# Layer-1 attention: the row-minimum pre-pass of the looped head groups, re-cut from whole query-tile units into per-bank chunks

A Trainium2 kernel in raw Bass, reviewed for correctness before it was run.

## The reference

~~~python
import numpy as np
import jax
import jax.numpy as jnp
def _softmax(x, axis=-1):
    return jax.nn.softmax(x, axis=axis)
def _gelu(x):
    return jax.nn.gelu(x, approximate=True)
def _silu(x):
    return jax.nn.silu(x)
def _sigmoid(x):
    return jax.nn.sigmoid(x)
def _layernorm(x, axis=-1, eps=1e-05):
    m = jnp.mean(x, axis=axis, keepdims=True)
    v = jnp.var(x, axis=axis, keepdims=True)
    return (x - m) / jnp.sqrt(v + eps)
def _scatter_add(tgt, idx, src, axis=0):
    return tgt.at[idx].add(src)
def _segment_sum(src, seg, n):
    return jax.ops.segment_sum(src, seg, n)
kernel_name = 'mk_prb_d2_jaxref_r8_f3d73e'
def setup_inputs(seed: int=0):
    np.random.seed(seed)
    _w = jnp.asarray
    def _L0_attn_setup():
        import jax, jax.numpy as jnp
        import numpy as np
        B, T, DM = (2, 512, 256)
        H, HKV, HD, CHUNK = (16, 4, 128, 128)
        N_REP = H // HKV
        def _chunked_attention(q, k, v):
            b, h, tq, d = q.shape
            tk = k.shape[2]
            n_chunks = tk // CHUNK
            scale = 1.0 / np.sqrt(d).astype(np.float32)
            k_chunks = k.reshape(b, h, n_chunks, CHUNK, d).transpose(2, 0, 1, 3, 4)
            v_chunks = v.reshape(b, h, n_chunks, CHUNK, d).transpose(2, 0, 1, 3, 4)
            starts = (jnp.arange(n_chunks) * CHUNK).astype(jnp.int32)
            q_pos = jnp.arange(tq)[:, None]
            def step(carry, xs):
                m, s, o = carry
                kc, vc, st = xs
                scores = scale * jnp.einsum('bhqd,bhkd->bhqk', q, kc)
                k_pos = st + jnp.arange(CHUNK)[None, :]
                mask = k_pos > q_pos
                scores = jnp.where(mask[None, None], -jnp.inf, scores)
                chunk_max = scores.max(axis=-1)
                new_max = jnp.maximum(m, chunk_max)
                exp_new = jnp.exp(scores - new_max[..., None])
                chunk_sum = exp_new.sum(axis=-1)
                scale_prev = jnp.exp(m - new_max)
                new_sum = scale_prev * s + chunk_sum
                new_out = scale_prev[..., None] * o + jnp.einsum('bhqk,bhkd->bhqd', exp_new, vc)
                return ((new_max, new_sum, new_out), None)
            init = (jnp.full((b, h, tq), -jnp.inf, jnp.float32), jnp.zeros((b, h, tq), jnp.float32), jnp.zeros((b, h, tq, d), jnp.float32))
            (m, s, o), _ = jax.lax.scan(step, init, (k_chunks, v_chunks, starts))
            return o / s[..., None]
        key = jax.random.key(seed)
        ks = jax.random.split(key, 5)
        s = 0.02
        return {'x': jax.random.normal(ks[0], (B, T, DM), jnp.float32), 'wq': jax.random.normal(ks[1], (DM, H * HD), jnp.float32) * s, 'wk': jax.random.normal(ks[2], (DM, HKV * HD), jnp.float32) * s, 'wv': jax.random.normal(ks[3], (DM, HKV * HD), jnp.float32) * s, 'wo': jax.random.normal(ks[4], (H * HD, DM), jnp.float32) * s}
    _L0_attn_in = _L0_attn_setup()
    def _L0_ffn_setup():
        import jax, jax.numpy as jnp
        import numpy as np
        HIDDEN = 256
        INTER = 688
        LUT_SIZE = 16
        def _ghost_linear(x, idx, lut):
            w = lut[idx]
            return jnp.einsum('bsh,oh->bso', x, w)
        key = jax.random.key(seed)
        k_x, k_lut, k_g, k_u, k_d = jax.random.split(key, 5)
        x = jax.random.normal(k_x, (2, 512, HIDDEN), dtype=jnp.float32)
        lut = jax.random.normal(k_lut, (LUT_SIZE,), dtype=jnp.float32) * 0.02
        gate_idx = jax.random.randint(k_g, (INTER, HIDDEN), 0, LUT_SIZE, dtype=jnp.int32)
        up_idx = jax.random.randint(k_u, (INTER, HIDDEN), 0, LUT_SIZE, dtype=jnp.int32)
        down_idx = jax.random.randint(k_d, (HIDDEN, INTER), 0, LUT_SIZE, dtype=jnp.int32)
        return {'x': x, 'lut': lut, 'gate_idx': gate_idx, 'up_idx': up_idx, 'down_idx': down_idx}
    _L0_ffn_in = _L0_ffn_setup()
    def _L1_attn_setup():
        import jax, jax.numpy as jnp
        import numpy as np
        D_MODEL = 256
        NUM_HEADS = 16
        D_HEAD = D_MODEL // NUM_HEADS
        key = jax.random.key(seed)
        kx, kq, kk, kv, ko = jax.random.split(key, 5)
        std = np.sqrt(2.0 / (D_MODEL + D_MODEL)).astype(np.float32)
        def tn(k):
            return std * jax.random.truncated_normal(k, -3.0, 3.0, (D_MODEL, D_MODEL), dtype=jnp.float32)
        return {'x': jax.random.normal(kx, (4, 256, D_MODEL), dtype=jnp.float32), 'w_q': tn(kq), 'w_k': tn(kk), 'w_v': tn(kv), 'w_o': tn(ko)}
    _L1_attn_in = _L1_attn_setup()
    def _L1_ffn_setup():
        import jax, jax.numpy as jnp
        import numpy as np
        B, S, H, I, E, NS, TOPK = (2, 128, 256, 176, 8, 1, 2)
        SCALE = 1.0
        key = jax.random.key(seed)
        ks = jax.random.split(key, 8)
        init = lambda k, shp: jax.random.normal(k, shp, dtype=jnp.float32) * 0.02
        return dict(x=jax.random.normal(ks[0], (B, S, H), dtype=jnp.float32), router_w=init(ks[1], (E, H)), shared_gate=init(ks[2], (I, H)), shared_up=init(ks[3], (I, H)), shared_down=init(ks[4], (H, I)), w_gate=init(ks[5], (E, I, H)), w_up=init(ks[6], (E, I, H)), w_down=init(ks[7], (E, H, I)))
    _L1_ffn_in = _L1_ffn_setup()
    _d = {'L0_attn_x': _L0_attn_in['x'], 'L0_attn_wq': _L0_attn_in['wq'], 'L0_attn_wk': _L0_attn_in['wk'], 'L0_attn_wv': _L0_attn_in['wv'], 'L0_attn_wo': _L0_attn_in['wo'], 'L0_ffn_lut': _L0_ffn_in['lut'], 'L0_ffn_gate_idx': _L0_ffn_in['gate_idx'], 'L0_ffn_up_idx': _L0_ffn_in['up_idx'], 'L0_ffn_down_idx': _L0_ffn_in['down_idx'], 'L1_attn_w_q': _L1_attn_in['w_q'], 'L1_attn_w_k': _L1_attn_in['w_k'], 'L1_attn_w_v': _L1_attn_in['w_v'], 'L1_attn_w_o': _L1_attn_in['w_o'], 'L1_ffn_router_w': _L1_ffn_in['router_w'], 'L1_ffn_shared_gate': _L1_ffn_in['shared_gate'], 'L1_ffn_shared_up': _L1_ffn_in['shared_up'], 'L1_ffn_shared_down': _L1_ffn_in['shared_down'], 'L1_ffn_w_gate': _L1_ffn_in['w_gate'], 'L1_ffn_w_up': _L1_ffn_in['w_up'], 'L1_ffn_w_down': _L1_ffn_in['w_down']}
    _x0 = _d['L0_attn_x']
    _d['L0_attn_x'] = jax.random.normal(jax.random.fold_in(jax.random.key(seed), 1), (1, 1024, 256), dtype=_x0.dtype)
    del _x0
    return _d
def reference(L0_attn_x, L0_attn_wq, L0_attn_wk, L0_attn_wv, L0_attn_wo, L0_ffn_lut, L0_ffn_gate_idx, L0_ffn_up_idx, L0_ffn_down_idx, L1_attn_w_q, L1_attn_w_k, L1_attn_w_v, L1_attn_w_o, L1_ffn_router_w, L1_ffn_shared_gate, L1_ffn_shared_up, L1_ffn_shared_down, L1_ffn_w_gate, L1_ffn_w_up, L1_ffn_w_down):
    def _L0_attn_ref(x, wq, wk, wv, wo):
        import jax, jax.numpy as jnp
        import numpy as np
        B, T, DM = (2, 512, 256)
        H, HKV, HD, CHUNK = (16, 4, 128, 128)
        N_REP = H // HKV
        def _chunked_attention(q, k, v):
            b, h, tq, d = q.shape
            tk = k.shape[2]
            n_chunks = tk // CHUNK
            scale = 1.0 / np.sqrt(d).astype(np.float32)
            k_chunks = k.reshape(b, h, n_chunks, CHUNK, d).transpose(2, 0, 1, 3, 4)
            v_chunks = v.reshape(b, h, n_chunks, CHUNK, d).transpose(2, 0, 1, 3, 4)
            starts = (jnp.arange(n_chunks) * CHUNK).astype(jnp.int32)
            q_pos = jnp.arange(tq)[:, None]
            def step(carry, xs):
                m, s, o = carry
                kc, vc, st = xs
                scores = scale * jnp.einsum('bhqd,bhkd->bhqk', q, kc)
                k_pos = st + jnp.arange(CHUNK)[None, :]
                mask = k_pos > q_pos
                scores = jnp.where(mask[None, None], -jnp.inf, scores)
                chunk_max = scores.max(axis=-1)
                new_max = jnp.maximum(m, chunk_max)
                exp_new = jnp.exp(scores - new_max[..., None])
                chunk_sum = exp_new.sum(axis=-1)
                scale_prev = jnp.exp(m - new_max)
                new_sum = scale_prev * s + chunk_sum
                new_out = scale_prev[..., None] * o + jnp.einsum('bhqk,bhkd->bhqd', exp_new, vc)
                return ((new_max, new_sum, new_out), None)
            init = (jnp.full((b, h, tq), -jnp.inf, jnp.float32), jnp.zeros((b, h, tq), jnp.float32), jnp.zeros((b, h, tq, d), jnp.float32))
            (m, s, o), _ = jax.lax.scan(step, init, (k_chunks, v_chunks, starts))
            return o / s[..., None]
        b, t, _ = x.shape
        q = (x @ wq).reshape(b, t, H, HD)
        k = (x @ wk).reshape(b, t, HKV, HD)
        v = (x @ wv).reshape(b, t, HKV, HD)
        k = jnp.repeat(k, N_REP, axis=2)
        v = jnp.repeat(v, N_REP, axis=2)
        q = q.transpose(0, 2, 1, 3)
        k = k.transpose(0, 2, 1, 3)
        v = v.transpose(0, 2, 1, 3)
        out = _chunked_attention(q, k, v)
        out = out.transpose(0, 2, 1, 3).reshape(b, t, H * HD)
        return out @ wo
    def _L0_ffn_ref(x, lut, gate_idx, up_idx, down_idx):
        import jax, jax.numpy as jnp
        import numpy as np
        HIDDEN = 256
        INTER = 688
        LUT_SIZE = 16
        def _ghost_linear(x, idx, lut):
            w = lut[idx]
            return jnp.einsum('bsh,oh->bso', x, w)
        gate = _ghost_linear(x, gate_idx, lut)
        up = _ghost_linear(x, up_idx, lut)
        h = jax.nn.silu(gate) * up
        return _ghost_linear(h, down_idx, lut)
    def _L1_attn_ref(x, w_q, w_k, w_v, w_o):
        import jax, jax.numpy as jnp
        import numpy as np
        D_MODEL = 256
        NUM_HEADS = 16
        D_HEAD = D_MODEL // NUM_HEADS
        b, s, _ = x.shape
        def split_heads(t):
            return t.reshape(b, s, NUM_HEADS, D_HEAD).transpose(0, 2, 1, 3)
        q = split_heads(x @ w_q)
        k = split_heads(x @ w_k)
        v = split_heads(x @ w_v)
        scale = 1.0 / np.sqrt(D_HEAD).astype(np.float32)
        scores = jnp.einsum('bhqd,bhkd->bhqk', q, k) * scale
        causal = jnp.tril(jnp.ones((s, s), dtype=bool))
        scores = jnp.where(causal, scores, -jnp.inf)
        probs = jax.nn.softmax(scores, axis=-1)
        attn = jnp.einsum('bhqk,bhkd->bhqd', probs, v)
        attn = attn.transpose(0, 2, 1, 3).reshape(b, s, D_MODEL)
        return attn @ w_o
    def _L1_ffn_ref(x, router_w, shared_gate, shared_up, shared_down, w_gate, w_up, w_down):
        import jax, jax.numpy as jnp
        import numpy as np
        B, S, H, I, E, NS, TOPK = (2, 128, 256, 176, 8, 1, 2)
        SCALE = 1.0
        Bs, Ss, Hs = x.shape
        flat = x.reshape(-1, Hs)
        N = flat.shape[0]
        g = flat @ shared_gate.T
        u = flat @ shared_up.T
        shared_out = jax.nn.sigmoid(g) * u @ shared_down.T
        logits = flat @ router_w.T
        weights = jax.nn.softmax(logits, axis=-1)
        top_w, top_idx = jax.lax.top_k(weights, TOPK)
        top_w = top_w * SCALE
        comb = jnp.zeros_like(weights).at[jnp.arange(N)[:, None], top_idx].add(top_w)
        xb = flat.astype(jnp.bfloat16)
        wg = w_gate.astype(jnp.bfloat16)
        wu = w_up.astype(jnp.bfloat16)
        wd = w_down.astype(jnp.bfloat16)
        ge = jnp.einsum('nh,eih->nei', xb, wg)
        ue = jnp.einsum('nh,eih->nei', xb, wu)
        he = jax.nn.sigmoid(ge) * ue
        de = jnp.einsum('nei,ehi->neh', he, wd)
        routed = (comb.astype(jnp.bfloat16)[:, :, None] * de).astype(jnp.float32).sum(axis=1)
        return x + shared_out.reshape(Bs, Ss, Hs) + routed.reshape(Bs, Ss, Hs)
    x = L0_attn_x
    xn = _layernorm(x, axis=-1)
    x = x + _L0_attn_ref(xn, L0_attn_wq, L0_attn_wk, L0_attn_wv, L0_attn_wo) + _L0_ffn_ref(xn, L0_ffn_lut, L0_ffn_gate_idx, L0_ffn_up_idx, L0_ffn_down_idx)
    xn = _layernorm(x, axis=-1)
    x = x + _L1_attn_ref(xn, L1_attn_w_q, L1_attn_w_k, L1_attn_w_v, L1_attn_w_o) + _L1_ffn_ref(xn, L1_ffn_router_w, L1_ffn_shared_gate, L1_ffn_shared_up, L1_ffn_shared_down, L1_ffn_w_gate, L1_ffn_w_up, L1_ffn_w_down)
    return x
_drawn_inputs = setup_inputs
def setup_inputs(seed=0):
    import zlib
    import numpy as np
    out = dict(_drawn_inputs(seed))
    spreads = {}
    factors = {'L0_attn_wq': 8.0,
     'L0_attn_wk': 8.0,
     'L1_ffn_router_w': 8.0,
     'L1_ffn_shared_gate': 47.91,
     'L1_ffn_w_gate': 8.0,
     'L1_ffn_w_up': 8.0,
     'L1_ffn_w_down': 8.0,
     'L1_ffn_shared_up': 3.432,
     'L1_ffn_shared_down': 3.432}
    for name, (base, spread) in spreads.items():
        noise = np.random.default_rng([zlib.crc32(name.encode()), seed]).standard_normal(out[name].shape)
        drawn = base * np.exp(spread * noise) if base else spread * noise
        out[name] = jnp.asarray(drawn.astype(out[name].dtype))
    for name, factor in factors.items():
        out[name] = (out[name] * factor).astype(out[name].dtype)
    return out
~~~

## The kernel before

This version passed the check below.

Parts that the change does not touch are left out, as marked.

~~~python
from contextlib import ExitStack
import concourse.bass as bass
from concourse import mybir
ALU = mybir.AluOpType
ACT = mybir.ActivationFunctionType
F32 = mybir.dt.float32
F32R = mybir.dt.float32r
BF16 = mybir.dt.bfloat16
I32 = mybir.dt.int32
U32 = mybir.dt.uint32
AX_X = mybir.AxisListType.X
P = 128
T = 1024
D = 256
TT = T // P
KT = D // P
BANK = 512
HALVES = T // BANK
EPS = 1e-5
HD0 = 128
G = 4
HG = 4
QKV = (HG + 2) * HD0
SCALE0 = float(HD0) ** -0.5
BLOCKS = TT * (TT + 1) // 2
ENTRIES = BLOCKS + TT
# ... lines 27 to 29 left out
LUT = 16
WCOLS = IT0 * P * KT
PIECE = 3 * WCOLS // G
# ... lines 33 to 36 left out
TERMS = ("HH", "HM", "MH", "HL", "LH", "MM")
SPLIT = 3
KS = len(TERMS) * HD1
ITEMS = HG * TT
E = 8
INTER1 = 176
REST1 = INTER1 - P
XT = E + E // 2
REST_AT = P // 2
BIG = 3.0e38
def causal_width(i):
    return (i + 1) * P
def key_chunks(i):
    w = causal_width(i)
    return [(c, min(BANK, w - c)) for c in range(0, w, BANK)]
# ... lines 52 to 55 left out
SCORES = [(i, h) for i in range(TT) for h in range(0, HG, heads_at_once(i))]
SCORE_NO = {key: n for n, key in enumerate(SCORES)}
SLOTS = len(SCORES) + TT
PROJECT_AT = (23, 24, 24, 25, 26, 26, 27, 28, 28, 29, 29, 29)
LOOK_UPS = "001111111111111111111111222220"
O_AFTER = 2
# ... lines 62 to 86 left out
STEPS = attention_steps()
ENTRY_NO = {(s[1], s[2]): n for n, s in enumerate([s for s in STEPS if s[0] == "T"])}
BLOCK_NO = {(s[1], s[2]): n for n, s in enumerate([s for s in STEPS if s[0] == "V"])}
ENTRY_AT = {n: key for key, n in ENTRY_NO.items()}
FIRST_ENTRY = [ENTRY_AT[min(n for n, key in ENTRY_AT.items() if key[0] == u)] for u in range(TT)]
def is_block(key):
    return key[1] <= key[0]
def two_layers(nc, x, wqkv0, wo0, lut, idx0, w1, router, shared, wg1, wu1, wd1, pick, out):
    ctx = ExitStack()
    with ctx:
        def sem(name):
            return ctx.enter_context(nc.semaphore(name))
        SIZE = {F32: 4, F32R: 4, I32: 4, U32: 4, BF16: 2}
# ... lines 100 to 109 left out
        ps = ctx.enter_context(nc.psum_tensor("ps", [P, 8, BANK], F32))
        T_BANK, O_BANK, Y_BANK = 4, 6, 7
        keep = Region(-(-nc.sbuf_base // 32) * 32)
        acc = keep.tile("acc", [P, TT, D], F32)
        xn = keep.tile("xn", [P, TT, D], F32)
        xh = keep.tile("xh", [P, KT, T], F32R)
        xl = keep.tile("xl", [P, KT, T], F32R)
        ident = keep.tile("ident", [P, P], F32)
        identb = keep.tile("identb", [P, P], BF16)
        maskb = keep.tile("maskb", [P, P], BF16)
        maskt = keep.tile("maskt", [P, P], BF16)
        stats = keep.tile("stats", [P, TT, 6], F32)
        mv = keep.tile("mv", [P, TT, 2], F32)
        ln = keep.tile("ln", [P, 6, TT], F32)
        iota_i = keep.tile("iota_i", [P, TT, E], I32)
        lut_sb = keep.tile("lut_sb", [P, LUT], F32)
        nmin = keep.tile("nmin", [P, 2, HG], F32)
        ssum = keep.tile("ssum", [P, 2, HG], F32)
        rsum = keep.tile("rsum", [P, 2, HG], F32)
        looked = Region(keep.at)
        w0 = looked.tile("w0", [P, 3 * WCOLS], F32)
        parted = Region(keep.at)
        part_q = {c: parted.tile("part_q" + c, [P, KT, T], BF16) for c in "HML"}
        part_k = {c: parted.tile("part_k" + c, [P, KT, T], BF16) for c in "HML"}
        staged = Region(keep.at)
        w1_st = staged.tile("w1_st", [P, KT, 4 * D], F32)
        sh_st = staged.tile("sh_st", [P, 3, 2 * D], F32)
        rest_at = max(looked.at, parted.at, staged.at)
        ra = Region(rest_at)
        kh = ra.tile("kh", [P, T], F32R)
        kl = ra.tile("kl", [P, T], F32R)
        vh = ra.tile("vh", [P, TT, P], F32R)
        vl = ra.tile("vl", [P, TT, P], F32R)
        qh = ra.tile("qh", [P, HG, T], F32R)
        ql = ra.tile("ql", [P, HG, T], F32R)
        wq_st = ra.tile("wq_st", [P, KT, QKV], F32)
        wq_h = ra.tile("wq_h", [P, KT, QKV], F32R)
        wq_l = ra.tile("wq_l", [P, KT, QKV], F32R)
        wo_st = ra.tile("wo_st", [P, HG, D], F32)
        wo_h = ra.tile("wo_h", [P, HG, D], F32R)
        wo_l = ra.tile("wo_l", [P, HG, D], F32R)
        prob = ra.tile("prob", [P, 2, HG, T], F32)
        PT_RING = 3
        pth = ra.tile("pth", [P, PT_RING, BANK], F32R)
        ptl = ra.tile("ptl", [P, PT_RING, BANK], F32R)
        rbc = ra.tile("rbc", [P, BANK], F32)
        on = ra.tile("on", [P, BANK], F32)
        oh = ra.tile("oh", [P, 2, BANK], F32R)
        ol = ra.tile("ol", [P, 2, BANK], F32R)
        idx_st = ra.tile("idx_st", [P, PIECE], I32)
        idxb = ra.tile("idxb", [P, PIECE], BF16)
        hit = ra.tile("hit", [P, 2, PIECE // 2], BF16)
        rm = Region(rest_at)
        hid0h = rm.tile("hid0h", [P, IT0, BANK], F32R)
        hid0l = rm.tile("hid0l", [P, IT0, BANK], F32R)
        act0 = rm.tile("act0", [P, 2, BANK], F32)
        hid0 = rm.tile("hid0", [P, 2, BANK], F32)
        assert rm.at - rest_at >= 4 * T * SIZE[F32]
        w0h = rm.tile("w0h", [P, 3 * WCOLS], F32R)
        w0l = rm.tile("w0l", [P, 3 * WCOLS], F32R)
        rl = Region(rm.at)
        w1o_h = rl.tile("w1o_h", [P, KT, D], F32R)
        w1o_l = rl.tile("w1o_l", [P, KT, D], F32R)
        xg = rl.tile("xg", [P, KT, XT * P], BF16)
        xu = rl.tile("xu", [P, KT, XT * P], BF16)
        xd = rl.tile("xd", [P, XT, D], BF16)
        sel = rl.tile("sel", [E, XT * P], BF16)
        rt_st = rl.tile("rt_st", [P, KT, E], F32)
        rt_h = rl.tile("rt_h", [P, KT, E], F32R)
        rt_l = rl.tile("rt_l", [P, KT, E], F32R)
        hidden = Region(rl.at)
        w1_h = rl.tile("w1_h", [P, KT, 3 * D], F32R)
        w1_l = rl.tile("w1_l", [P, KT, 3 * D], F32R)
        xhid = hidden.tile("xhid", [P, XT, BANK], BF16)
# ... lines 184 to 186 left out
        qs = rs.tile("qs", [KS + SPLIT, H1, T], BF16)
        ks = rs.tile("ks", [KS + SPLIT, H1, T], BF16)
        assert rs.at <= rm.at
        xb = behind.tile("xb", [P, KT, T], BF16)
        rout = behind.tile("rout", [P, 8, TT * E], F32)
        top_i = behind.tile("top_i", [P, TT, E], U32)
        comb = behind.tile("comb", [P, TT, E], BF16)
        iota8 = behind.tile("iota8", [P, TT, E], F32)
        moe = Region(behind.at)
        sh_h = moe.tile("sh_h", [P, 3, 2 * D], F32R)
        sh_l = moe.tile("sh_l", [P, 3, 2 * D], F32R)
        hid1h = moe.tile("hid1h", [P, 2 * HALVES, BANK], F32R)
        hid1l = moe.tile("hid1l", [P, 2 * HALVES, BANK], F32R)
        routed = Region(moe.at)
        diff = Region(moe.at).tile("diff", [P, 2, BANK], F32)
        act1 = moe.tile("act1", [P, 2, BANK], F32)
        hid1 = moe.tile("hid1", [P, 2, BANK], F32)
        xact = routed.tile("xact", [P, 2, BANK], BF16)
        xraw = routed.tile("xraw", [P, 2, BANK], BF16)
        xw = routed.tile("xw", [P, 2, BANK], BF16)
        combt = routed.tile("combt", [E, T], BF16)
        a1 = Region(behind.at)
        PT1_RING = 4
        pt1 = a1.tile("pt1", [P, PT1_RING, T], F32)
        r1 = Region(keep.at)
        vg = r1.tile("vg", [P, TT, HG, 32], F32)
        att = r1.tile("att", [P, TT, D], F32)
        ot = r1.tile("ot", [P, T], F32)
        rows = r1.tile("rows", [SPLIT * HG, T], BF16)
        low = r1.tile("low", [P, 3, ITEMS], F32)
        lowb = r1.tile("lowb", [P, TT, SPLIT, HG], BF16)
        rden = r1.tile("rden", [P, TT, HG], F32)
        assert r1.at <= rest_at
        v1 = xn
        for r in (ra, rm, rl, behind, moe, a1):
            assert r.at <= nc.sbuf_usable_end, (r.at, nc.sbuf_usable_end)
        s_x, s_wq, s_wo = sem("s_x"), sem("s_wq"), sem("s_wo")
        s_const, s_wsplit, s_wosplit = sem("s_const"), sem("s_wsplit"), sem("s_wosplit")
        s_pool = sem("s_pool")
        s_dve = sem("s_dve")
        s_var, s_sd, s_xn = sem("s_var"), sem("s_sd"), sem("s_xn")
        s_xt, s_xth, s_xtl = sem("s_xt"), sem("s_xth"), sem("s_xtl")
        pj, pj_h, pj_l = sem("pj"), sem("pj_h"), sem("pj_l")
        sc, nm, ex, rc = sem("sc"), sem("nm"), sem("ex"), sem("rc")
        tr, tr_h, tr_l, tr_r = sem("tr"), sem("tr_h"), sem("tr_l"), sem("tr_r")
        pvb, onorm, osplit = sem("pvb"), sem("onorm"), sem("osplit")
        yp, ya = sem("yp"), sem("ya")
        s_out = sem("s_out")
        s_lut, s_idx, s_idxb, s_piece = sem("s_lut"), sem("s_idx"), sem("s_idxb"), sem("s_piece")
        w0_h, w0_l = sem("w0_h"), sem("w0_l")
        m0_gu, m0_act, m0_hid, m0_h, m0_l, m0_y, m0_add = (sem("m0_" + n) for n in ("gu", "act", "hid", "h", "l", "y", "add"))
        s_w1, s_sh, s_rt, s_xw, s_w1split, s_shsplit, s_rtsplit = (
            sem(n) for n in ("s_w1", "s_sh", "s_rt", "s_xw", "s_w1split", "s_shsplit", "s_rtsplit"))
        s_xb, s_res = sem("s_xb"), sem("s_res")
        p1, p1_h, p1_diff, p1_mid, p1_parts, s_stack = (
            sem(n) for n in ("p1", "p1_h", "p1_diff", "p1_mid", "p1_parts", "s_stack"))
        s_lg, s_lgx, s_e8, s_comb = (sem(n) for n in ("s_lg", "s_lgx", "s_e8", "s_comb"))
        sh_gu, sh_act, sh_hid, sh_hh, sh_hl, sh_y, sh_add = (sem("sh_" + n) for n in ("gu", "act", "hid", "hh", "hl", "y", "add"))
        x_gu, x_act, x_raw, x_wp, x_w, x_hid, x_y, x_add = (
            sem("x_" + n) for n in ("gu", "act", "raw", "wp", "w", "hid", "y", "add"))
        s_ct, s_combt = sem("s_ct"), sem("s_combt")
        a_sc, a_min, a_low, a_t, a_row, a_dma = (sem("a_" + n) for n in ("sc", "min", "low", "t", "row", "dma"))
        b_s, b_e, b_v, b_o, b_t, b_att = (sem("b_" + n) for n in ("s", "e", "v", "o", "t", "att"))
        s_vz, s_vg, s_ones, s_scratch = sem("s_vz"), sem("s_vg"), sem("s_ones"), sem("s_scratch")
        s_at, s_ath, s_atl, f_y, f_add = (sem(n) for n in ("s_at", "s_ath", "s_atl", "f_y", "f_add"))
        block = ctx.enter_context(nc.Block())
        scratch = nc.dram_tensor("scratch", (2, SPLIT, D, T), BF16, kind="Internal").ap()
        STACK_DMAS = 2 * len(TERMS)
        PJ = 12
        CHUNKS = [("k", 0), ("k", 1)] + [("q", h, c) for c in range(2) for h in range(HG)] + [("v", 0), ("v", 1)]
        def steps(more):
            kept = [st for st in STEPS if more or st[0] != "P" or st[1] in (0, 2, 4, 6)]
            return [("W", st[1] // 2) if st[0] == "P" and not more else st for st in kept]
        def f32(ap):
            return ap.bitcast(F32)
        def half_cols(half):
            return slice(half * BANK, (half + 1) * BANK)
        KEY_ORDER = [b for j in range(TT // 2) for b in (j, TT - 1 - j)]
        def key_block(n):
            return KEY_ORDER[n % TT]
        def query_width(n):
            return (TT - key_block(n)) * P
        ROWS_AT = ITEMS - TT + 3
        def pace():
            item = [query_width(n) + P for n in range(1, ITEMS - TT)]
            unit = [causal_width(n // HG) + BANK for n in range(ITEMS)]
            begun = [0]
            for n in range(len(item)):
                done = sum(item[:n + 1]) / sum(item)
                begun.append(sum(sum(unit[:k + 1]) <= done * sum(unit) + 1 for k in range(ITEMS)))
            return begun + [ITEMS] * (ITEMS - len(begun))
        BEGUN = pace()
        def units_beside(n):
            return range(BEGUN[n - 1] if n else 0, BEGUN[n])
        def unit_bank(n):
            return A_BANK + (n % 2 if n < WIDE else 0)
        def low_rows():
            return ps[0:SPLIT * HG, A_BANK, :].bitcast(BF16)
        WIDE = next(i for i in range(TT) if causal_width(i) > BANK) * HG
        PER_HALF = [list(range(WIDE // HALVES * half, WIDE // HALVES * (half + 1)))
                    + list(range(WIDE + (ITEMS - WIDE) // HALVES * half, WIDE + (ITEMS - WIDE) // HALVES * (half + 1)))
                    for half in range(HALVES)]
        FIRST_PASS = [n for half in PER_HALF for n in half]
        BESIDE_HIDDEN = len(PER_HALF[0]) - (ITEMS - WIDE) // HALVES
        BESIDE_DOWN = (ITEMS - WIDE) // (TT // 2)
        def first_bank(k):
            return 6 + k % 2 if FIRST_PASS[k] < WIDE else 2 * (k % 2)
        def beside_hidden(half, it):
            at = half * len(PER_HALF[0])
            return range(at + BESIDE_HIDDEN * it // XT, at + BESIDE_HIDDEN * (it + 1) // XT)
        def beside_down(pair):
            at = (pair // 2 + 1) * BESIDE_HIDDEN + pair * BESIDE_DOWN
            return range(at, at + BESIDE_DOWN)
        O1_BANK, A_BANK = 4, 6
        def softmax_end(u):
            return SCORE_NO[(u, HG - heads_at_once(u))] + 1
        def unit_scores(i, h):
            s = 2 * (SCORE_NO[(i, h)] % 2)
            n = heads_at_once(i)
            return ps[:, s:s + 2, :].rearrange("p b n -> p (b n)")[:, 0:n * score_stride(i)].rearrange(
                "p (h k) -> p h k", h=n)[:, :, 0:causal_width(i)]
        def score_slot(h, w):
            return ps[:, 2 * (h % 2):2 * (h % 2) + 2, :].rearrange("p b n -> p (b n)")[:, 0:w]
        def pair_cols(t):
            return ps[:, 6 + t % 4 // 2, t % 2 * D:(t % 2 + 1) * D]
        def rows0(it):
            return P if it < IT0 - 1 else LAST0
        def rows1(it):
            return P if it == 0 else REST1
        CHUNKS1 = [(s, mt, half) for s in "qk" for mt in range(KT) for half in range(HALVES)] + [
            ("v", t, t + 1) for t in range(0, TT, 2)]
# ... lines 318 to 361 left out
        def _(pool):
            pool.memset(ident[:], 0.0).then_inc(s_pool, 1)
            pool.memset(identb[:], 0.0).then_inc(s_pool, 1)
            pool.memset(maskb[:], 0.0).then_inc(s_pool, 1)
            pool.memset(maskt[:], 0.0).then_inc(s_pool, 1)
            pool.memset(w0[:], 0.0).then_inc(s_pool, 1)
# ... lines 368 to 390 left out
            def unit_split(g, u):
# ... lines 392 to 397 left out
                pool.tensor_tensor(ol[:, u % 2, :], on[:], f32(oh[:, u % 2, :]), ALU.subtract).then_inc(osplit, 1)
            def group(g, last):
                split_wo(g)
                for u in range(TT):
# ... lines 402 to 426 left out
            pool.wait_ge(m0_y, TT // 2)
            pool.memset(ks[KS:KS + SPLIT, :, :], 1.0).then_inc(s_ones, 1)
            pool.wait_ge(s_ones, 1)
            pool.wait_ge(s_scratch, 16 * 2 * KT * SPLIT)
# ... lines 431 to 434 left out
        def _(act):
# ... lines 436 to 459 left out
            def large_weights(n):
                cols = slice(n * WCOLS // 2, (n + 1) * WCOLS // 2)
                act.activation(w0h[:, cols], w0[:, cols], ACT.Copy).then_inc(w0_h, 1)
            def group(g, more):
                for st in steps(more):
                    if st[0] == "P":
                        projected(g + 1, st[1])
                    elif st[0] == "W":
                        act.wait_ge(ex, G * len(SCORES))
                        large_weights(st[1])
                    elif st[0] == "E":
                        _, i, h0 = st
                        act.wait_ge(nm, g * len(SCORES) + SCORE_NO[(i, h0)] + 1)
                        if i >= 2:
                            act.wait_ge(tr, g * ENTRIES + ENTRY_NO[(i - 2, i - 2)] + 1)
# ... lines 475 to 501 left out
            for n in range(4, 6):
                large_weights(n)
            def hidden_parts(n, ready, large, hidden_, r, signal, it):
                act.wait_ge(ready, n + 1)
                act.activation(large[0:r, it, :], hidden_[0:r, n % 2, :], ACT.Copy).then_inc(signal, 1)
            for n in range(HALVES * IT0):
# ... lines 508 to 556 left out
            def exponential(g, n):
                w = query_width(n)
                act.wait_ge(b_s, g * ITEMS + n + 1)
                act.activation(pt1[:, n % PT1_RING, 0:w], score_slot(n, w), ACT.Exp, scale=-1.0).then_inc(b_e, 1)
            def group1(g, more):
                for n in range(1, ITEMS):
                    if n >= PT1_RING:
                        act.wait_ge(b_v, g * ITEMS + n - PT1_RING + 1)
                    exponential(g, n)
                if more:
                    act.wait_ge(b_v, (g + 1) * ITEMS - PT1_RING + 1)
                    exponential(g + 1, 0)
                act.wait_ge(b_v, (g + 1) * ITEMS)
                for c in range(HALVES):
                    act.activation(ot[:, half_cols(c)], ps[:, O1_BANK + c, :], ACT.Copy).then_inc(b_o, 1)
                if more:
                    values(g + 1)
            act.wait_ge(s_vz, 2)
            act.wait_ge(p1_h, len(CHUNKS1))
            values(0)
            exponential(0, 0)
# ... lines 578 to 584 left out
        def _(dve):
# ... lines 586 to 651 left out
            def small_weights(n):
                dve.wait_ge(w0_h, n + 1)
                cols = slice(n * WCOLS // 2, (n + 1) * WCOLS // 2)
                dve.tensor_tensor(w0l[:, cols], w0[:, cols], f32(w0h[:, cols]), ALU.subtract).then_inc(w0_l, 1)
            def group(g, more):
                for st in steps(more):
                    if st[0] == "P":
# ... lines 659 to 661 left out
                    elif st[0] == "M":
                        _, i, h = st
                        n = heads_at_once(i)
                        dve.wait_ge(sc, g * len(SCORES) + SCORE_NO[(i, h)] + 1)
                        dve.tensor_reduce(nmin[:, i % 2, h:h + n], unit_scores(i, h), AX_X, ALU.min).then_inc(nm, 1)
                    elif st[0] == "L":
                        look_up(g, st[1])
                    elif st[0] == "T":
                        key = st[1:]
                        m = ENTRY_NO[key]
                        if key == FIRST_ENTRY[key[0]]:
                            u = key[0]
                            dve.wait_ge(ex, g * len(SCORES) + softmax_end(u))
                            dve.reciprocal(rsum[:, u % 2, :], ssum[:, u % 2, :]).then_inc(rc, 1)
                        if is_block(key):
# ... lines 677 to 698 left out
            for n in range(4, 6):
                small_weights(n)
            def add_tile(ready, n, t, bank, signal):
                dve.wait_ge(ready, n + 1)
                dve.tensor_tensor(acc[:, t, :], ps[:, bank, 0:D], acc[:, t, :], ALU.add).then_inc(signal, 1)
            def add_pair(pair, ready, signal):
                dve.wait_ge(ready, pair + 1)
                tiles = acc[:, 2 * pair:2 * pair + 2, :].rearrange("p t d -> p (t d)")
                dve.tensor_tensor(tiles, ps[:, 6 + pair % 2, :], tiles, ALU.add).then_inc(signal, 1)
# ... lines 708 to 732 left out
            for c in range(2 * KT * HALVES):
                side, mt, half = CHUNKS1[c]
                parts, scale = (part_q, -SCALE1) if side == "q" else (part_k, 1.0)
                dve.wait_ge(p1_h, c + 1)
                if c >= 2:
# ... lines 738 to 750 left out
            logits = ps[:, 0, 0:TT * E].rearrange("p (t e) -> p t e", t=TT)
            link(dve.tensor_reduce(ln[:, 0, :], logits, AX_X, ALU.max))
            dve.tensor_tensor(by_expert(1), logits, wide(ln[:, 0, :].rearrange("p (t a) -> p t a", a=1)),
                              ALU.subtract).then_inc(s_lgx, 1)
            dve.wait_ge(s_e8, 1)
            link(dve.tensor_reduce(ln[:, 1, :], by_expert(2), AX_X, ALU.add))
            link(dve.reciprocal(ln[:, 2, :], ln[:, 1, :]))
            link(dve.tensor_tensor(by_expert(3), by_expert(2), wide(ln[:, 2, :].rearrange("p (t a) -> p t a", a=1)),
# ... lines 759 to 761 left out
            link(ins)
            for t in range(TT):
                ins = dve.max_index(top_i[:, t, :], by_expert(4)[:, t, :], by_expert(3)[:, t, :])
            link(ins)
            link(dve.tensor_copy(by_expert(5), top_i[:]))
            dve.tensor_tensor(by_expert(6), iota8[:], wide(by_expert(5)[:, :, 0:1]), ALU.is_equal)
            link(dve.tensor_tensor(by_expert(7), iota8[:], wide(by_expert(5)[:, :, 1:2]), ALU.is_equal))
            link(dve.tensor_tensor(by_expert(6), by_expert(6), by_expert(7), ALU.add))
            dve.tensor_tensor(comb[:], by_expert(6), by_expert(3), ALU.mult).then_inc(s_comb, 1)
            def minima(g, n, bank, k):
                i = n // HG
                w = causal_width(i)
                dve.wait_ge(a_sc, g * ITEMS + k + 1)
                dve.tensor_reduce(low[:, 0, n:n + 1],
                                  ps[:, bank:bank + -(-w // BANK), :].rearrange("p b n -> p (b n)")[:, 0:w], AX_X,
                                  ALU.min).then_inc(a_min, 1)
            dve.wait_ge(s_res, 1)
            for n in range(HALVES * 2):
                r = rows1(n % 2)
                dve.wait_ge(sh_act, n + 1)
                if n >= 2:
                    dve.wait_ge(sh_hl, n - 1)
                dve.tensor_tensor(hid1[0:r, n % 2, :], ps[0:r, 3 + 2 * (n % 2), :], act1[0:r, n % 2, :],
                                  ALU.mult).then_inc(sh_hid, 1)
                if n > 0:
# ... lines 787 to 794 left out
            for half in range(HALVES):
                for it in range(XT):
                    n = half * XT + it
                    dve.wait_ge(x_act, n + 1)
                    if n >= 2:
                        dve.wait_ge(x_hid, n - 1)
                    dve.tensor_tensor(xraw[:, n % 2, :], ps[:, 2 * (n % 2) + 1, :], xact[:, n % 2, :],
                                      ALU.mult).then_inc(x_raw, 1)
                    if it > 0:
                        weighted(n - 1)
                    for k in beside_hidden(half, it):
                        minima(0, FIRST_PASS[k], first_bank(k), k)
                weighted(n)
                for pair in range(2 * half, 2 * half + 2):
                    add_pair(pair, x_y, x_add)
                    for k in beside_down(pair):
                        minima(0, FIRST_PASS[k], first_bank(k), k)
            def minima_parts(g):
                base = g * (2 * SPLIT - 1)
                dve.wait_ge(a_min, (g + 1) * ITEMS)
                by = [low[:, m, :].rearrange("p (t h) -> p t h", t=TT) for m in range(3)]
                dve.tensor_scalar(lowb[:, :, 0, :], by[0], -1.0, None, ALU.mult).then_inc(a_low, 1)
                dve.wait_ge(a_low, base + 1)
                dve.scalar_tensor_tensor(out=by[1], in0=by[0], scalar=-1.0, in1=lowb[:, :, 0, :],
                                         op0=ALU.mult, op1=ALU.subtract).then_inc(a_low, 1)
                dve.wait_ge(a_low, base + 2)
                dve.tensor_copy(lowb[:, :, 1, :], by[1]).then_inc(a_low, 1)
                dve.wait_ge(a_low, base + 3)
                dve.tensor_tensor(by[2], by[1], lowb[:, :, 1, :], ALU.subtract).then_inc(a_low, 1)
# ... lines 824 to 828 left out
            def outputs(g):
                dve.wait_ge(b_t, g + 1)
                o = ps[:, A_BANK:A_BANK + 2, :].rearrange("p b (t h d) -> p (b t) h d", t=4, h=HG)
                dve.reciprocal(rden[:], o[:, :, :, HD1]).then_inc(b_att, 1)
                dve.wait_ge(b_att, g * 3 + 2)
                for c in range(2):
                    t = slice(c * 4, c * 4 + 4)
                    r = rden[:, t, :].rearrange("p t (h a) -> p t h a", a=1).broadcast_to([P, 4, HG, HD1])
                    dst = att[:, t, bass.ds(g * (HG * HD1), HG * HD1)].rearrange("p t (h d) -> p t h d", h=HG)
                    dve.tensor_tensor(dst, o[:, t, :, 0:HD1], r, ALU.mult).then_inc(b_att, 1)
            minima_parts(0)
            minima_rows(0)
            dve.wait_ge(a_row, 1)
            dve.memset(rden[:], 1.0).then_inc(b_att, 1)
            with dve.Fori(0, G1 - 1) as g:
                for n in range(ITEMS):
                    minima(g + 1, n, unit_bank(n), n)
                minima_parts(g + 1)
                minima_rows(g + 1)
                outputs(g)
            outputs(G1 - 1)
            for c in range(KT * HALVES):
                dve.wait_ge(s_ath, c + 1)
                kt, cols = c // HALVES, half_cols(c % HALVES)
                dve.tensor_tensor(xl[:, kt, cols], ps[:, c, :], f32(xh[:, kt, cols]), ALU.subtract).then_inc(s_atl, 1)
            for t in range(TT):
                add_tile(f_y, t, t, 4 + t % 4, f_add)
        @block.tensor
        def _(pe):
            def mm(out_, l, r, first, last, **kw):
                return pe.matmul(out_, l, r, start=first, stop=last, skip_group_check=True, **kw)
            def mm3(o, lh, ll, rh, rl, first, last):
                mm(o, lh, rh, first, False)
                mm(o, lh, rl, False, False)
                return mm(o, ll, rh, False, last)
            def transpose_input(layer):
                for c in range(KT * HALVES):
# ... lines 866 to 873 left out
            def project(g, c):
# ... lines 875 to 877 left out
                if c >= 4:
                    pe.wait_ge(pj_l, g * PJ + c - 3)
                bank = ps[:, c % 4, :]
                if chunk[0] == "v":
                    first = True
# ... lines 883 to 900 left out
                ins.then_inc(pj, 1)
            def group(g, more):
                for st in steps(more):
                    if st[0] == "P":
                        if st[1] == 0:
                            pe.wait_ge(ex, (g + 1) * len(SCORES))
                        project(g + 1, st[1])
                    elif st[0] == "S":
# ... lines 909 to 912 left out
                        if n >= 2:
                            pe.wait_ge(ex, g * len(SCORES) + n - 1)
                        tok = slice(i * P, (i + 1) * P)
                        scores_ = unit_scores(i, h)
# ... lines 917 to 927 left out
                    elif st[0] == "T":
# ... lines 929 to 938 left out
                        if is_block(key):
                            pe.wait_ge(ex, g * len(SCORES) + softmax_end(u))
                        else:
                            pe.wait_ge(rc, g * TT + u + 1)
# ... lines 943 to 950 left out
                    elif st[0] == "V":
# ... lines 952 to 959 left out
                        mm(o, vh[:, j, :], ptl[:, r, :], False, False)
                        mm(o, vl[:, j, :], pth[:, r, :], False, j == u).then_inc(pvb, 1)
                    elif st[0] == "O":
                        u = st[1]
# ... lines 964 to 1010 left out
            pe.wait_ge(s_w1split, 4)
            for c, (side, a_, b_) in enumerate(CHUNKS1):
                if c >= 8:
                    pe.wait_ge(p1_diff, c - 7)
                bank = ps[:, chunk1_bank(c), :]
                for kt in range(KT):
                    if side == "v":
                        for k, t in enumerate((a_, b_)):
                            tok = slice(t * P, (t + 1) * P)
                            ins = mm3(bank[:, k * D:(k + 1) * D], xh[:, kt, tok], xl[:, kt, tok],
                                      w1_h[:, kt, 2 * D:3 * D], w1_l[:, kt, 2 * D:3 * D],
                                      kt == 0 and k == 0, kt == KT - 1 and k == 1)
                    else:
                        w = slice("qk".index(side) * D + a_ * P, "qk".index(side) * D + (a_ + 1) * P)
                        cols = half_cols(b_)
                        ins = mm3(bank, w1_h[:, kt, w], w1_l[:, kt, w], xh[:, kt, cols], xl[:, kt, cols],
                                  kt == 0, kt == KT - 1)
                ins.then_inc(p1, 1)
            pe.wait_ge(p1_diff, 2 * KT * HALVES)
            pe.wait_ge(s_rtsplit, 2)
            for t in range(TT):
                tok = slice(t * P, (t + 1) * P)
                for kt in range(KT):
                    ins = mm3(ps[:, 0, t * E:(t + 1) * E], xh[:, kt, tok], xl[:, kt, tok], rt_h[:, kt, :],
                              rt_l[:, kt, :], t == 0 and kt == 0, t == TT - 1 and kt == KT - 1)
            ins.then_inc(s_lg, 1)
            def first_pass(g, n, bank, read):
                i, h = n // HG, n % HG
                if read > 0:
                    pe.wait_ge(a_min, g * ITEMS + read)
                query = qs[0:KS, g * HG + h, i * P:(i + 1) * P]
                chunks = key_chunks(i)
                for c, (k0, m) in enumerate(chunks):
                    mm(ps[:, bank + c, 0:m], query, ks[0:KS, g * HG + h, k0:k0 + m], True, False)
                k0, m = chunks[-1]
                mm(ps[:, bank + len(chunks) - 1, m - P:m], identb[:], maskb[:], False, True).then_inc(a_sc, 1)
            def first_group_pass(k):
                if k == 0:
                    pe.wait_ge(s_stack, 16 * STACK_DMAS)
                first_pass(0, FIRST_PASS[k], first_bank(k), k - 1)
            pe.wait_ge(s_shsplit, 2)
            pe.wait_ge(p1_h, len(CHUNKS1))
            for half in range(HALVES):
                for it in range(2):
                    n = half * 2 + it
                    if n >= 2:
                        pe.wait_ge(sh_hid, n - 1)
                    for which in range(2):
                        for kt in range(KT):
# ... lines 1060 to 1076 left out
            for t in range(TT):
                ins = pe.transpose(comb_rows()[:, t * P:(t + 1) * P], comb[:, t, :], identb[:])
            ins.then_inc(s_ct, 1)
            pe.wait_ge(s_xw, 64)
            pe.wait_ge(s_combt, 1)
            pe.wait_ge(sh_add, TT // 2)
            for half in range(HALVES):
                for it in range(XT):
# ... lines 1085 to 1087 left out
                    if half > 0 and it == 0:
                        pe.wait_ge(a_min, half * len(PER_HALF[0]))
                        pe.wait_ge(x_add, 2 * half)
                    for which, w_ in enumerate((xg, xu)):
# ... lines 1092 to 1097 left out
                    mm(ps[:, 4 + n % 2, :], sel[:, it * P:(it + 1) * P], combt[:, half_cols(half)],
                       True, True).then_inc(x_wp, 1)
                    for k in beside_hidden(half, it):
                        first_group_pass(k)
                pe.wait_ge(a_min, half * len(PER_HALF[0]) + BESIDE_HIDDEN)
                for pair in range(2 * half, 2 * half + 2):
                    if pair >= 2:
# ... lines 1105 to 1120 left out
            def scores(g, n):
# ... lines 1122 to 1125 left out
                if n >= 2:
                    pe.wait_ge(b_e, g * ITEMS + n - 1)
                keys = ks[:, g * HG + h, j * P:(j + 1) * P]
                for c, q0 in enumerate(range(0, w, BANK)):
                    m = min(BANK, w - q0)
                    ins = mm(ps[:, 2 * (n % 2) + c, 0:m], keys,
                             qs[:, g * HG + h, j * P + q0:j * P + q0 + m], True, c > 0)
                mm(ps[:, 2 * (n % 2), 0:P], identb[:], maskt[:], False, True).then_inc(b_s, 1)
            def weigh(g, n):
                h, j = n // TT, key_block(n)
                pe.wait_ge(b_e, g * ITEMS + n + 1)
                if n == 0:
                    pe.wait_ge(s_vg, g + 1)
                for c in range(HALVES):
                    q0 = max(j * P, c * BANK)
                    q1 = (c + 1) * BANK
                    if q0 >= q1:
                        continue
                    ins = mm(ps[32 * h:32 * h + 32, O1_BANK + c, q0 - c * BANK:BANK], vg[:, j, h, :],
                             pt1[:, n % PT1_RING, q0 - j * P:q1 - j * P], j == 0, j == TT // 2 - 1 + c)
                ins.then_inc(b_v, 1)
            def group1(g, more):
                for n in range(ITEMS):
                    if more and n == 1:
                        pe.wait_ge(b_att, g * 3 + 1)
                    if n + 1 < ITEMS:
                        scores(g, n + 1)
                    elif more:
                        scores(g + 1, 0)
                    for m in units_beside(n) if more else ():
                        first_pass(g + 1, m, unit_bank(m), m if m >= WIDE else m - 1)
                    if more and n == ROWS_AT:
                        minima_rows(g + 1)
                    weigh(g, n)
                if more:
                    pe.wait_ge(a_row, g + 2)
                else:
                    pe.wait_ge(b_att, g * 3 + 1)
                pe.wait_ge(b_o, (g + 1) * HALVES)
                for t in range(TT):
                    ins = pe.transpose(ps[:, A_BANK + t // 4, (t % 4) * P:(t % 4 + 1) * P],
                                       ot[:, t * P:(t + 1) * P], ident[:])
                ins.then_inc(b_t, 1)
# ... lines 1169 to 1172 left out
            with pe.Fori(0, G1 - 1) as g:
                group1(g, True)
            group1(G1 - 1, False)
            pe.wait_ge(b_att, G1 * 3 + 1)
            for c in range(KT * HALVES):
# ... lines 1178 to 1191 left out
def kernel(**inputs):
# ... lines 1193 to 1238 left out
    ap = [nc.dram_tensor(k, v.shape, mybir.dt.from_np(v.dtype), kind="ExternalInput").ap() for k, v in arrays.items()]
    out = nc.dram_tensor("out", (T, D), F32, kind="ExternalOutput").ap()
# ... lines 1241 to 1244 left out
~~~

## The change

The pre-pass that finds each query row's minimum score used to treat one query tile of one head as a unit, so a unit wider than 512 keys took both spare PSUM banks and could not overlap with its own reduction. The work is now listed as `PASS`, one entry per 512-column chunk, and the entries alternate between banks 6 and 7 so that the tensor engine fills one while the vector engine reduces the other. The two partial minima of a wide tile go to `low[:, 0, n]` and `low[:, 1, n]` and are merged by one elementwise minimum before they are split into bf16 parts. The first group, which runs beside the expert layer, keeps its whole-unit schedule.

~~~diff
--- before.py
+++ after.py
@@ -244,8 +244,9 @@
         sh_gu, sh_act, sh_hid, sh_hh, sh_hl, sh_y, sh_add = (sem("sh_" + n) for n in ("gu", "act", "hid", "hh", "hl", "y", "add"))
         x_gu, x_act, x_raw, x_wp, x_w, x_hid, x_y, x_add = (
             sem("x_" + n) for n in ("gu", "act", "raw", "wp", "w", "hid", "y", "add"))
         s_ct, s_combt = sem("s_ct"), sem("s_combt")
+        a_both = sem("a_both")
         a_sc, a_min, a_low, a_t, a_row, a_dma = (sem("a_" + n) for n in ("sc", "min", "low", "t", "row", "dma"))
         b_s, b_e, b_v, b_o, b_t, b_att = (sem("b_" + n) for n in ("s", "e", "v", "o", "t", "att"))
         s_vz, s_vg, s_ones, s_scratch = sem("s_vz"), sem("s_vg"), sem("s_ones"), sem("s_scratch")
         s_at, s_ath, s_atl, f_y, f_add = (sem(n) for n in ("s_at", "s_ath", "s_atl", "f_y", "f_add"))
@@ -265,22 +266,21 @@
         def key_block(n):
             return KEY_ORDER[n % TT]
         def query_width(n):
             return (TT - key_block(n)) * P
+        PASS = [(n, c) for n in range(ITEMS) for c in range(len(key_chunks(n // HG)))]
         ROWS_AT = ITEMS - TT + 3
         def pace():
             item = [query_width(n) + P for n in range(1, ITEMS - TT)]
-            unit = [causal_width(n // HG) + BANK for n in range(ITEMS)]
+            step = [key_chunks(n // HG)[c][1] + P for n, c in PASS]
             begun = [0]
             for n in range(len(item)):
                 done = sum(item[:n + 1]) / sum(item)
-                begun.append(sum(sum(unit[:k + 1]) <= done * sum(unit) + 1 for k in range(ITEMS)))
-            return begun + [ITEMS] * (ITEMS - len(begun))
+                begun.append(sum(sum(step[:k + 1]) <= done * sum(step) + 1 for k in range(len(PASS))))
+            return begun + [len(PASS)] * (ITEMS - len(begun))
         BEGUN = pace()
-        def units_beside(n):
+        def pass_beside(n):
             return range(BEGUN[n - 1] if n else 0, BEGUN[n])
-        def unit_bank(n):
-            return A_BANK + (n % 2 if n < WIDE else 0)
         def low_rows():
             return ps[0:SPLIT * HG, A_BANK, :].bitcast(BF16)
         WIDE = next(i for i in range(TT) if causal_width(i) > BANK) * HG
         PER_HALF = [list(range(WIDE // HALVES * half, WIDE // HALVES * (half + 1)))
@@ -767,15 +767,15 @@
             dve.tensor_tensor(by_expert(6), iota8[:], wide(by_expert(5)[:, :, 0:1]), ALU.is_equal)
             link(dve.tensor_tensor(by_expert(7), iota8[:], wide(by_expert(5)[:, :, 1:2]), ALU.is_equal))
             link(dve.tensor_tensor(by_expert(6), by_expert(6), by_expert(7), ALU.add))
             dve.tensor_tensor(comb[:], by_expert(6), by_expert(3), ALU.mult).then_inc(s_comb, 1)
-            def minima(g, n, bank, k):
-                i = n // HG
-                w = causal_width(i)
-                dve.wait_ge(a_sc, g * ITEMS + k + 1)
-                dve.tensor_reduce(low[:, 0, n:n + 1],
-                                  ps[:, bank:bank + -(-w // BANK), :].rearrange("p b n -> p (b n)")[:, 0:w], AX_X,
-                                  ALU.min).then_inc(a_min, 1)
+            def minimum(dst, ready, width, bank):
+                dve.wait_ge(a_sc, ready)
+                dve.tensor_reduce(dst, ps[:, bank:bank + -(-width // BANK), :].rearrange("p b n -> p (b n)")[:, 0:width],
+                                  AX_X, ALU.min).then_inc(a_min, 1)
+            def first_group_minimum(k):
+                n = FIRST_PASS[k]
+                minimum(low[:, 0, n:n + 1], k + 1, causal_width(n // HG), first_bank(k))
             dve.wait_ge(s_res, 1)
             for n in range(HALVES * 2):
                 r = rows1(n % 2)
                 dve.wait_ge(sh_act, n + 1)
@@ -802,17 +802,16 @@
                                       ALU.mult).then_inc(x_raw, 1)
                     if it > 0:
                         weighted(n - 1)
                     for k in beside_hidden(half, it):
-                        minima(0, FIRST_PASS[k], first_bank(k), k)
+                        first_group_minimum(k)
                 weighted(n)
                 for pair in range(2 * half, 2 * half + 2):
                     add_pair(pair, x_y, x_add)
                     for k in beside_down(pair):
-                        minima(0, FIRST_PASS[k], first_bank(k), k)
+                        first_group_minimum(k)
             def minima_parts(g):
                 base = g * (2 * SPLIT - 1)
-                dve.wait_ge(a_min, (g + 1) * ITEMS)
                 by = [low[:, m, :].rearrange("p (t h) -> p t h", t=TT) for m in range(3)]
                 dve.tensor_scalar(lowb[:, :, 0, :], by[0], -1.0, None, ALU.mult).then_inc(a_low, 1)
                 dve.wait_ge(a_low, base + 1)
                 dve.scalar_tensor_tensor(out=by[1], in0=by[0], scalar=-1.0, in1=lowb[:, :, 0, :],
@@ -835,15 +834,21 @@
                     t = slice(c * 4, c * 4 + 4)
                     r = rden[:, t, :].rearrange("p t (h a) -> p t h a", a=1).broadcast_to([P, 4, HG, HD1])
                     dst = att[:, t, bass.ds(g * (HG * HD1), HG * HD1)].rearrange("p t (h d) -> p t h d", h=HG)
                     dve.tensor_tensor(dst, o[:, t, :, 0:HD1], r, ALU.mult).then_inc(b_att, 1)
+            dve.wait_ge(a_min, ITEMS)
             minima_parts(0)
             minima_rows(0)
             dve.wait_ge(a_row, 1)
             dve.memset(rden[:], 1.0).then_inc(b_att, 1)
             with dve.Fori(0, G1 - 1) as g:
-                for n in range(ITEMS):
-                    minima(g + 1, n, unit_bank(n), n)
+                for k, (n, c) in enumerate(PASS):
+                    minimum(low[:, c, n:n + 1], g * len(PASS) + ITEMS + k + 1, key_chunks(n // HG)[c][1],
+                            A_BANK + k % 2)
+                dve.wait_ge(a_min, (g + 1) * len(PASS) + ITEMS)
+                dve.tensor_tensor(low[:, 0, WIDE:ITEMS], low[:, 0, WIDE:ITEMS], low[:, 1, WIDE:ITEMS],
+                                  ALU.min).then_inc(a_both, 1)
+                dve.wait_ge(a_both, g + 1)
                 minima_parts(g + 1)
                 minima_rows(g + 1)
                 outputs(g)
             outputs(G1 - 1)
@@ -1033,22 +1038,25 @@
                 for kt in range(KT):
                     ins = mm3(ps[:, 0, t * E:(t + 1) * E], xh[:, kt, tok], xl[:, kt, tok], rt_h[:, kt, :],
                               rt_l[:, kt, :], t == 0 and kt == 0, t == TT - 1 and kt == KT - 1)
             ins.then_inc(s_lg, 1)
-            def first_pass(g, n, bank, read):
-                i, h = n // HG, n % HG
-                if read > 0:
-                    pe.wait_ge(a_min, g * ITEMS + read)
-                query = qs[0:KS, g * HG + h, i * P:(i + 1) * P]
-                chunks = key_chunks(i)
-                for c, (k0, m) in enumerate(chunks):
-                    mm(ps[:, bank + c, 0:m], query, ks[0:KS, g * HG + h, k0:k0 + m], True, False)
-                k0, m = chunks[-1]
-                mm(ps[:, bank + len(chunks) - 1, m - P:m], identb[:], maskb[:], False, True).then_inc(a_sc, 1)
+            def first_pass(g, n, c, bank):
+                i, h = n // HG, g * HG + n % HG
+                k0, m = key_chunks(i)[c]
+                last = c == len(key_chunks(i)) - 1
+                ins = mm(ps[:, bank, 0:m], qs[0:KS, h, i * P:(i + 1) * P], ks[0:KS, h, k0:k0 + m], True, not last)
+                if last:
+                    ins = mm(ps[:, bank, m - P:m], identb[:], maskb[:], False, True)
+                return ins
             def first_group_pass(k):
                 if k == 0:
                     pe.wait_ge(s_stack, 16 * STACK_DMAS)
-                first_pass(0, FIRST_PASS[k], first_bank(k), k - 1)
+                if k >= 2:
+                    pe.wait_ge(a_min, k - 1)
+                n = FIRST_PASS[k]
+                for c in range(len(key_chunks(n // HG))):
+                    ins = first_pass(0, n, c, first_bank(k) + c)
+                ins.then_inc(a_sc, 1)
             pe.wait_ge(s_shsplit, 2)
             pe.wait_ge(p1_h, len(CHUNKS1))
             for half in range(HALVES):
                 for it in range(2):
@@ -1151,10 +1159,12 @@
                     if n + 1 < ITEMS:
                         scores(g, n + 1)
                     elif more:
                         scores(g + 1, 0)
-                    for m in units_beside(n) if more else ():
-                        first_pass(g + 1, m, unit_bank(m), m if m >= WIDE else m - 1)
+                    for k in pass_beside(n) if more else ():
+                        if k >= 2:
+                            pe.wait_ge(a_min, g * len(PASS) + ITEMS + k - 1)
+                        first_pass(g + 1, *PASS[k], A_BANK + k % 2).then_inc(a_sc, 1)
                     if more and n == ROWS_AT:
                         minima_rows(g + 1)
                     weigh(g, n)
                 if more:
~~~

## The check

The check is the build for the chip, then a run in the instruction-level simulator with its race detector on. The run must end, and the outputs must be finite and agree with the reference within bounds. The ways it can end:

A. it passes
B. a data race: two accesses to the same memory (SBUF, PSUM or DRAM) that nothing orders, a PSUM bank conflict among them
C. a semaphore race: a wait that different increments can meet, or an increment or clear that is not ordered with a wait and can change what the wait sees
D. deadlock or hang: instructions wait on each other for ever, whether the build finds the cycle, the simulator stops, or the run times out
E. NaN or inf turns up in an output or on the way
F. wrong values: finite, but they differ from the reference by more than the check allows
G. a read of memory that was never written or still holds another tile's data, or an access out of bounds
H. the build refuses the kernel: no space, an operand or instruction that the hardware rules do not allow, or a check of the builder such as low-precision accumulation
I. the chip stops the program with an error

## The review, before the run

**Counts.** `TT` = 8, `HG` = 4 and `ITEMS` = 32. `WIDE` is 16, because `causal_width(4)` = 640 is the first above 512. `PASS` therefore has 16 + 2·16 = 48 entries. The first group still makes 32 increments of `a_sc` and 32 of `a_min`. Each of the three looped trips makes 48 of each.
- DVE waits for `g * len(PASS) + ITEMS + k + 1`, which is exactly entry k's `a_sc` increment.
- PE waits for `g * len(PASS) + ITEMS + k - 1`, which is the `a_min` value after the reduction of entry k-2, the last reader of bank `A_BANK + k % 2`.
- DVE's closing wait, `(g + 1) * len(PASS) + ITEMS`, is the full trip. Only one engine increments each semaphore, in order.

**PSUM banks 6 and 7.** Entries 0 and 1 carry no `a_min` wait. `BEGUN[0]` is 0, so no entry is issued at n = 0. At n = 1 PE first passes `pe.wait_ge(b_att, g * 3 + 1)`. For g ≥ 1 this covers the reads in `outputs(g - 1)`. For g = 0 it covers the memset after `a_row`, which follows all first-group reductions. In steady state PE writes the opposite bank from the one DVE reads, so there is no collision. The transposes of `ot` into these banks still follow `pe.wait_ge(a_row, g + 2)`, which lies behind all reductions.

**Pacing.** `begun` has 1 + 23 values and is padded to 32 with 48. `done` is 1.0 at the last computed value, so all 48 entries are issued by n = 23. `ROWS_AT` is 27, so `minima_rows(g + 1)` comes after every entry. DVE's reductions need only `a_sc`, so the two-deep handshake cannot form a cycle.

**`low`.** This was the most doubtful place, since plane 1 now has two uses: partial minima and the residual `by[1]`.
- RAW: the merge follows the full `a_min` wait, and `minima_parts` follows `dve.wait_ge(a_both, g + 1)`.
- WAR inside a trip: the merge reads plane 1 before `scalar_tensor_tensor` overwrites it, with `a_both` between them.
- WAR across trips: the last reader of `by[1]` is the subtraction that makes `by[2]`. It increments `a_low`; the wait on it should sit in the omitted lines before `by[2]` is used. That wait is not visible here, but the printed `pe.wait_ge(b_att, g * 3 + 1)`, which stands before every looped `a_sc` increment, covers this reader too. The later `a_t`/`a_row` exchange also stands between the trips.
- Initialisation: `low[:, 1, 16:32]` is written for all sixteen wide units before the merge reads it. The merge touches no column below `WIDE`.
- The VectorE page of the Trainium skill says a same-engine read-after-write needs a semaphore. Both new dependencies have one.

**Wait moved out of `minima_parts`.** Group 0 now has `dve.wait_ge(a_min, ITEMS)` just before the call, and looped groups wait before the merge. Neither case is lost.

**Matmul flags.** A non-last chunk is a single matmul with start and stop. The last chunk starts, then adds the mask with start False in the same bank, on columns `m - P:m`. Start clears only its own bank, as the PSUM page says, so the chunk in the other bank is untouched. For i = 4 the second chunk is 128 columns wide, all of it the diagonal block, and every row keeps an unmasked key.

**First group.** `first_group_pass` keeps the `k - 1` wait for k ≥ 2, writes `first_bank(k) + c`, and increments `a_sc` once on the mask matmul. `first_group_minimum` still reduces across both banks.

**Numerics.** The minimum of two partial minima is exact, so `low[:, 0, :]` holds the same values as before.

**Build.** One more semaphore brings the visible total to roughly 100, against the 256 on the core, of which some are reserved. Each reduction stays within one bank, and all operands start at partition 0. `g * 48` is the same kind of expression as the existing `g * 3`. No visible line still uses `unit_bank`, `units_beside` or `minima`.

**Least trust:** reuse of `low[:, 1, :]` across trips, followed by any omitted wait that still counts `a_min` in units of `ITEMS`.

A 90%, B 3%, C 2%, D 2%, E 0.5%, F 1%, G 0.5%, H 1%, I 0%.

Forecast: A.

## The result

The version passed the check.

## Why

The run passed. What follows is read from the code. No run with a wait removed is shown, so every consequence of a slip below is not run.

**Semaphore bases.** The first group makes 32 increments each of `a_sc` and `a_min`. Each looped trip makes 48, because `PASS` has 16 narrow entries and 2·16 wide ones.

Every visible looped wait uses that base: `g * len(PASS) + ITEMS + k + 1` on DVE, `g * len(PASS) + ITEMS + k - 1` on PE, and `(g + 1) * len(PASS) + ITEMS` before the merge. Suppose PE had kept `g * ITEMS`. At g = 1, k = 2 it would wait for 65 where 81 is needed. The count already stands at 80 when that trip starts, so the wait would order nothing and bank 6 could be rewritten during its reduction.

**Banks 6 and 7.** Entry k goes to `A_BANK + k % 2`, and PE first waits for the reduction of entry k - 2, the previous reader of that bank. Using `c` instead of `k % 2` would put all 16 narrow entries in bank 6. The wait does not cover the reduction of entry k - 1, so PE could write the bank DVE was reading. For wide entries the two choices agree, since they begin at index 16.

**Entries 0 and 1.** They have no `a_min` wait. `begun = [0]` leaves n = 0 without entries. At n = 1, `pe.wait_ge(b_att, g * 3 + 1)` comes before them in PE's code. It covers the reads in `outputs(g - 1)`, and at g = 0 the memset that follows `a_row`. A pacing that issued an entry at n = 0 would have run ahead of that wait.

**Pacing against the row transposes.** The last computed `BEGUN` value, at n = 23, is 48, and `ROWS_AT` is 27. All entries are therefore issued before `minima_rows(g + 1)` on PE.

**Plane 1 of `low`.** It first holds the second chunk's minima and later the residual `by[1]`.
- The merge reads it after the full `a_min` wait.
- `minima_parts` starts after `dve.wait_ge(a_both, g + 1)`.

Without the second wait, `minima_parts` would read the merge's output straight behind it on one engine. The VectorE page of the Trainium skill says that the pipeline drain between two such instructions does not make that read safe, and that a semaphore does. The merge covers only `WIDE:ITEMS`, so it never uses plane 1 where this trip wrote no minimum.

**Values.** Each chunk's first matmul has start True in its own bank, and the mask is added only to the last chunk, on its last 128 columns. The minimum of two chunk minima equals the minimum over the whole row.

**Not settled.** The lines that end `minima_parts`, the body of `minima_rows`, and the other users of `a_row` are left out. The `a_low` wait on the last reader of `by[1]` is therefore inferred. The pass is consistent with it but does not isolate it. Whether the new cut is faster is also not shown.

## On a chip

The PSUM page of the Trainium skill says two engines in one bank and quadrant at once raise an error rather than stall, so on a chip the looped entries rest on the `a_min` and `a_sc` waits that keep PE and DVE in opposite banks, on the `b_att` wait before entries 0 and 1, and on the `a_row` wait before the transposes. The visible code supports the first two; what raises `a_row` is left out. Nothing shown ran this version on a chip, and nothing shown measures whether the finer overlap saves time.

## The review in hindsight

The forecast was right. The deciding step was counting `PASS` as 48 and then checking each looped wait against 32 + 48·g. It was joined to the observation that `BEGUN[0]` is 0, so the two entries without an `a_min` wait fall behind `pe.wait_ge(b_att, g * 3 + 1)`.

Plane 1 of `low` was rightly singled out as the place of least trust. The review said openly that one link there is not visible, and kept 3% for a data race.

There is one small flaw. Under "Build" it says "Each reduction stays within one bank". That holds for the looped entries and for the narrow units of the first group. For wide units of the first group, `minimum` spans two banks through `-(-width // BANK)`, as the review itself says under "First group". The slip has no consequence, because that access is the same as before the change.

## What to carry to other kernels

When a unit of work is cut into smaller ones, recount every semaphore that counted the old units. Check the base at the second trip of the loop, where a stale base that is too small may already be satisfied and order nothing. With two banks in rotation, check that the bank index and the wait distance follow the same counter, and find what guards the first two entries, which have no such wait. Where a buffer takes on a second use, list its reads and writes over two trips, and look for a semaphore even between two instructions of one engine when the second reads what the first wrote.
